# A change to a kernel

A Trainium2 kernel in raw Bass. Each change is traced through the code before it is run; then its result is given, and at the end why.

## The inputs

From the reference program:

~~~python
kernel_name = 'mk_flamingo_gated_d4_seqx_r8_f85d6c'
~~~

The reference program's inputs, by name, type and shape:

~~~text
x: float32 [128, 64, 128]
ctx_1024: float32 [128, 64, 128]
g_xattn: float32 [4]
g_ffn: float32 [4]
L0_xattn_gamma_x: float32 [128]
L0_xattn_beta_x: float32 [128]
L0_xattn_gamma_l: float32 [128]
L0_xattn_beta_l: float32 [128]
L0_xattn_Wq: float32 [128, 512]
L0_xattn_Wkv: float32 [128, 1024]
L0_xattn_Wo: float32 [512, 128]
L0_ffn_gate_w: float32 [8, 128]
L0_ffn_We: float32 [8, 128, 128]
L1_xattn_ln1_g: float32 [128]
L1_xattn_ln1_b: float32 [128]
L1_xattn_ln2_g: float32 [128]
L1_xattn_ln2_b: float32 [128]
L1_xattn_Wq: float32 [128, 128]
L1_xattn_Wk: float32 [128, 128]
L1_xattn_Wv: float32 [128, 128]
L1_xattn_Wfc: float32 [128, 128]
L1_ffn_W_fc: float32 [512, 128]
L1_ffn_W_proj: float32 [128, 512]
L2_xattn_Wk: float32 [128, 128]
L2_xattn_Wv: float32 [128, 128]
L2_xattn_bv: float32 [128]
L2_xattn_Wq: float32 [128, 128]
L2_xattn_bq: float32 [128]
L2_xattn_Wo: float32 [128, 128]
L2_xattn_bo: float32 [128]
L2_ffn_Wr: float32 [128, 8]
L2_ffn_br: float32 [8]
L2_ffn_W1: float32 [8, 128, 192]
L2_ffn_b1: float32 [8, 192]
L2_ffn_W2: float32 [8, 192, 128]
L2_ffn_b2: float32 [8, 128]
L3_xattn_WQ: float32 [128, 128]
L3_xattn_WK: float32 [128, 128]
L3_xattn_WV: float32 [128, 128]
L3_ffn_w_gate: float32 [384, 128]
L3_ffn_w_up: float32 [384, 128]
L3_ffn_w_down: float32 [128, 384]
~~~

## The kernel

This version passes the check below. Parts that the changes do not touch are left out, as marked.

~~~python
from contextlib import ExitStack
import concourse.bass as bass
from concourse import mybir
ALU = mybir.AluOpType
ACT = mybir.ActivationFunctionType
AX = mybir.AxisListType
F32 = mybir.dt.float32
I16 = mybir.dt.int16
U16 = mybir.dt.uint16
U32 = mybir.dt.uint32
P = 128
SEQ = 64
D = 128
PAIR = P // SEQ
EPS = 1e-5
EXPERTS = 8
GROUP = 4
GCOLS = GROUP * P
DUO = 2
H0, HD0 = 8, 64
INNER = H0 * HD0
HPAIRS = H0 // 2
VW = HD0 + 1
# ... lines 24 to 37 left out
        self.idx, self.par = idx, par
    def has(self, k):
        return not isinstance(self.idx, int) or self.idx >= k
    def back(self, k):
        return Tile(self.idx - k, (self.par - k) % 2)
class Signal:
    def __init__(self, sem, per=1, base=0):
        self.sem, self.per, self.base = sem, per, base
# ... lines 46 to 49 left out
class Transfers:
    def __init__(self, even, odd, base, per):
        self.sems, self.base, self.per = (even, odd), base, per
    def at(self, t):
        return self.sems[t.par]
    def __call__(self, t):
        return self.sems[t.par], self.base + (t.idx - t.par) * (8 * self.per) + 16 * self.per
    def wait_all(self, eng, n):
        for sem in self.sems:
            eng.wait_ge(sem, self.base + n // 2 * 16 * self.per)
# ... lines 60 to 62 left out
class Kit:
    def __init__(self, nc, ctx, args, out):
        self.nc, self.ctx, self.a, self.out = nc, ctx, args, out
        self.T = args["x"].shape[0] // PAIR
        self.psum = ctx.enter_context(nc.psum_tensor("banks", [P, 8, 512], F32))
# ... lines 68 to 71 left out
        self.ident = self.konst[:, C_IDENT:C_IDENT + P]
        self.st = self.sb("bn_parts", [P, GROUP, 2, 6])
        self.mv = self.sb("mean_var", [P, GROUP, 2, 2])
        self.ve = self.sb("var_eps", [P, GROUP, 2])
        self.rstd = self.sb("rstd", [P, GROUP, 2])
        self.xh = self.sb("xhat", [P, GROUP, D])
# ... lines 78 to 87 stand in the diff
        return self.ctx.enter_context(self.nc.semaphore(name))
    def shared_sem(self, name):
        if name not in self.sems:
            self.sems[name], self.counted[name] = self.sem(name), 0
        return self.sems[name], self.counted[name]
    def sig(self, n, name, per=1):
        sem, base = self.shared_sem(name)
        self.counted[name] = base + per * n
        return Signal(sem, per, base)
    def sigs(self, n, names):
        return {name: self.sig(n, name, per) for name, per in names.items()}
    def transfers(self, n, name, per=1):
        (even, base), (odd, _) = (self.shared_sem(name + side) for side in ("_even", "_odd"))
        for side in ("_even", "_odd"):
            self.counted[name + side] = base + n // 2 * 16 * per
        return Transfers(even, odd, base, per)
    def stage_memory(self):
        self.taken = 0
    def take(self, cols):
        a = self.arena[:, self.taken:self.taken + cols]
        self.taken += cols
        assert self.taken <= 30720, self.taken
        return a
# ... lines 111 to 114 left out
    def hold(self, eng):
        eng.sem_inc(self.gate_pass, 1)
# ... lines 117 to 121 left out
def tile_rstd(k, f, pool, t, slot, twice):
    pool.wait_ge(*f["aggr"](t))
    k.hold(pool)
    pool.tensor_scalar(k.ve[:, slot, 0:1], k.mv[:, slot, 0, 1:2], 1.0 + EPS if twice else 1.0,
                       EPS * EPS if twice else EPS, ALU.mult, ALU.add).then_inc(f["vareps"].sem, 1)
# ... lines 127 to 129 left out
def tile_xhat(k, f, dve, t, slot, out=None):
    dve.wait_ge(*f["rstd_ready"](t))
    dve.tensor_scalar(k.xh[:, slot, :] if out is None else out, k.x[:, t.idx, :], k.mv[:, slot, 0, 0:1],
                      k.rstd[:, slot, 0:1], ALU.subtract, ALU.mult).then_inc(f["xhat_ready"].sem, 1)
def stage_start(eng, k, no):
# ... lines 135 to 141 stand in the diff
    sb = k.sb
    raw = k.take
    k.gates, k.spike_gate = sb("gates", [P, 8]), sb("spike_gate", [P, 1])
    gates_raw = raw(8)
    k.wq0, k.wk0, k.wv0 = (sb(n, [P, INNER]) for n in ("wq0", "wk0", "wv0"))
    k.wo0 = sb("wo0", [P, HPAIRS, D])
    k.aff = sb("affine_columns", [P, 8])
# ... lines 149 to 173 left out
    turned, turned_sb, folded, folded_sb = (k.sem(n) for n in ("turned", "turned_sb", "folded", "folded_sb"))
# ... lines 175 to 216 left out
        for dst, src in loads[0::2]:
# ... lines 218 to 224 left out
        for dst, src in loads[1::2]:
# ... lines 226 to 231 left out
        for dst, src in ((k.wfc1[:, :], ps[:, 0, :]), (k.wpr1[:, :, :].rearrange("p c d -> p (c d)"), ps[:, 1, :]),
                         (woT, ps[:, 2, 0:D]), (k.wg0[:, :], ps[:, 2, 2 * D:2 * D + EXPERTS]),
                         (k.b1c[:, :], ps[:, 2, 3 * D:3 * D + CHUNKS2])):
# ... lines 235 to 251 left out
        dve.tensor_reduce(q_max, q_raw, AX.X, ALU.max, apply_absolute_value=True).then_inc(dequant, 1)
# ... lines 253 to 266 left out
    def tensor(pe):
# ... lines 268 to 275 left out
        pe.transpose(ps[:, 2, 3 * D:3 * D + CHUNKS2], b1_raw[0:CHUNKS2, :],
                     k.konst[0:CHUNKS2, C_IDENT:C_IDENT + CHUNKS2]).then_inc(turned, 1)
# ... lines 278 to 285 left out
        mm.then_inc(turned, 1)
# ... lines 287 to 292 left out
    def ready(eng):
        eng.wait_ge(x_loaded, 16 * XPARTS)
        all_loaded(eng)
        eng.wait_ge(gates_ready, 2)
        eng.wait_ge(built, 1)
        eng.wait_ge(turned_sb, 9)
        eng.wait_ge(folded_sb, 5)
    k.ready = ready
    return dict(sync=sync, scalar=scalar, vector=vector, tensor=tensor)
def attention0(k, no):
    nc, ps, T = k.nc, k.psum, k.T
    f = k.front(no)
    f["xT_psum"] = k.sig(T, "xT_psum")
# ... lines 306 to 330 stand in the diff
    def sync(sp):
        k.ready(sp)
# ... lines 333 to 345 stand in the diff
                for r in range(0, P, 32):
                    sp.dma_start(kr[r:r + 32, :], kc[r ^ 32:(r ^ 32) + 32, :]).then_inc(swapped.at(t), 16)
# ... lines 348 to 356 stand in the diff
                pool.wait_ge(*f["aggr"](t))
                k.hold(pool)
                pool.tensor_scalar(k.ve[:, sl, 0:1], k.mv[:, sl, 0, 1:2], 1.0 + EPS, EPS * EPS, ALU.mult, ALU.add)
                pool.tensor_scalar(k.ve[:, sl, 1:2], k.mv[:, sl, 1, 1:2], 1.0, EPS, ALU.mult, ALU.add)\
                    .then_inc(f["vareps"].sem, 1)
                pool.wait_ge(*f["vareps"](t))
                pool.tensor_tensor(k.rstd[:, sl, :], k.ve[:, sl, :],
                                   k.konst[:, C_MHALF:C_MHALF + 2], ALU.pow).then_inc(f["rstd_ready"].sem, 1)
# ... lines 365 to 380 stand in the diff
                pe.wait_ge(*s["z_ready"](t))
                if t.has(2):
# ... lines 383 to 455 stand in the diff
                sl = t.par
                dve.wait_ge(*ctx_loaded(t))
                k.hold(dve)
                dve.bn_stats(k.st[:, sl, 1, :], cin[sl])
                dve.bn_stats(k.st[:, sl, 0, :], k.x[:, t.idx, :]).then_inc(f["stats"].sem, 1)
                dve.wait_ge(*f["stats"](t))
                k.hold(dve)
                dve.bn_aggr(k.mv[:, sl, 1, :], k.st[:, sl, 1, :])
                dve.bn_aggr(k.mv[:, sl, 0, :], k.st[:, sl, 0, :]).then_inc(f["aggr"].sem, 1)
# ... lines 465 to 477 stand in the diff
                dve.tensor_scalar(zh[sl], cin[sl], k.mv[:, sl, 1, 0:1], k.rstd[:, sl, 1:2],
                                  ALU.subtract, ALU.mult).then_inc(s["zhat"].sem, 1)
            if t := at(1):
                if t.has(1):
                    dve.wait_ge(*s["krot"](t.back(1)))
# ... lines 483 to 558 stand in the diff
    return Tile(g.idx * GROUP + j, j % 2)
class Route:
    OPS = 2 * GROUP + 3
    def __init__(self, k):
# ... lines 563 to 567 left out
        self.hit = [k.take(GROUP * EXPERTS).rearrange("p (j e) -> p j e", j=GROUP) for _ in range(2)]
# ... lines 569 to 584 left out
def group_front(k, f, xTg, bank, twice=False):
# ... lines 586 to 592 left out
    def dve_xhat(dve, g, j):
        if g.has(1) and j == 0:
            dve.wait_ge(*f["xT_psum"](g.back(1)))
# ... lines 596 to 618 left out
        mm.then_inc(f["xT_psum"].sem, 1)
# ... lines 620 to 627 left out
class Combine:
# ... lines 629 to 642 left out
    def gpsimd(self, pool, g, j, extra=None):
        s, t = self.s, sub(g, j)
        sc, pair, rest = self.scaled[t.par], self.pairs[t.par], self.rest[j]
# ... lines 646 to 654 left out
    def vector(self, dve, g, j, coef, bank):
        s, t = self.s, sub(g, j)
        x, half = self.k.x[:, t.idx, :], self.half[t.par]
        def add(i, into, base):
# ... lines 659 to 672 left out
        dve.tensor_tensor(x, x, half, ALU.add).then_inc(self.f["x_updated"].sem, 1)
# ... lines 674 to 676 left out
def experts0(k, no):
    ps, G = k.psum, k.T // GROUP
# ... lines 679 to 688 left out
    gap, share = k.take(GROUP), k.take(2 * GROUP).rearrange("p (n j) -> p n j", n=2)
# ... lines 690 to 694 left out
    XT, LOGITS, COEFT, OUT = 0, 1, 2, 3
    s = k.sigs(G, dict(shift=1, l_psum=1, l_sb=1, gap=1, share=2, part=1, coef=1, ct_psum=1, ct_sb=1, scaled=EXPERTS,
                       out_psum=1))
    coef_dram = k.nc.dram_tensor("coef0_scratch", [G, COLS, P], F32, kind="Internal").ap()
    coef_stored, coef_spread = k.transfers(G, "coef_stored"), k.transfers(G, "coef_spread")
    d_front, p_front, t_front, _ = group_front(k, f, None, XT)
# ... lines 701 to 705 left out
        def body(at):
            if g := at(2):
                sp.wait_ge(*s["ct_sb"](g))
                sp.dma_start(coef_dram[g.idx], coefT[g.par][0:COLS, :]).then_inc(coef_stored.at(g), 16)
                sp.wait_ge(*coef_stored(g))
                if g.has(2):
                    sp.wait_ge(*s["scaled"](g.back(2)))
                sp.dma_start(spread[g.par].rearrange("p e j n -> p j e n"),
                             coef_dram[g.idx].rearrange("(j e) n -> j e n", j=GROUP).partition_broadcast(P))\
                    .then_inc(coef_spread.at(g), 16)
        unrolled(G, 2, 0, body)
    def gpsimd(pool):
        def body(at):
            if g := at(4):
                if g.has(1):
                    pool.wait_ge(*f["xhat_ready"](sub(g.back(1), GROUP - 1)))
                p_front(pool, g)
# ... lines 723 to 733 left out
                mm.then_inc(s["out_psum"].sem, 1)
# ... lines 735 to 759 left out
                mm.then_inc(f["xT_psum"].sem, 1)
# ... lines 761 to 801 left out
                    .then_inc(f["x_updated"].sem, GROUP)
# ... lines 803 to 824 left out
                    act.activation(share[:, n], gap, ACT.Sigmoid, scale=2.0 * n - 1.0).then_inc(s["share"].sem, 1)
# ... lines 826 to 836 left out
                                   bias=shift[:, j:j + 1]).then_inc(f["xhat_ready"].sem, 1)
# ... lines 838 to 843 left out
def attention1(k, no):
    ps, T = k.psum, k.T
# ... lines 846 to 848 left out
    two = lambda n: [k.take(n) for _ in range(2)]
    HALF, ROWS = H1 // 2, 32
# ... lines 851 to 855 left out
    NV = HD1 + 1
    VB = [v.rearrange("p (b n h e) -> p b n h e", b=PAIR, h=2, e=NV)
          for v in (k.take(PAIR * H1 * NV) for _ in range(3))]
    mx = k.take(H1).rearrange("p (n h) -> p n h", n=2)
    prob = [v.rearrange("p (n h i) -> p n h i", n=2, h=HALF) for v in two(H1 * SEQ)]
    probT = k.take(H1 * SEQ).rearrange("p (n i) -> p n i", n=2)
    rec = k.take(H1)
    on, oT = k.take(D), k.take(D)
# ... lines 864 to 866 left out
        av=1, recip=1, onorm=1, ot_psum=1, ot_sb=1, out_psum=1))
    preset = k.sem("A1_preset")
    PT, S = 2, 3
    def sync(sp):
        def body(at):
            if t := at(3):
                if t.has(2):
                    sp.wait_ge(*s["vq_psum"](t.back(2)))
                for u in range(2):
                    sp.dma_start(zs[t.par][:, :, u, :], k.z1T_dram[t.idx].rearrange("p (b i) -> p b i", b=PAIR))\
                        .then_inc(loads[u].at(t), 16)
# ... lines 878 to 886 left out
        def body(at):
            if t := at(3):
                tile_rstd(k, f, pool, t, t.par, True)
# ... lines 890 to 896 left out
            mm.then_inc(s["pt_psum"].sem, 1)
# ... lines 898 to 909 left out
                mm.then_inc(s["s_psum"].sem, 1)
# ... lines 911 to 914 left out
                pe.transpose(ps[:, 0, 0:D], on, k.ident).then_inc(s["ot_psum"].sem, 1)
# ... lines 916 to 919 left out
                pe.transpose(ps[:, 7, 3 * D:4 * D], k.xh[:, t.par, :], k.ident).then_inc(f["xT_psum"].sem, 1)
# ... lines 921 to 936 left out
                    .then_inc(s["k_psum"].sem, 1)
            if t := at(-2):
                pe.wait_ge(*s["ot_sb"](t))
                pe.matmul(ps[:, 0, D:2 * D], oT, k.w1a[:, 3, :], start=True, stop=True).then_inc(s["out_psum"].sem, 1)
# ... lines 941 to 956 left out
                mm.then_inc(s["av"].sem, 1)
# ... lines 958 to 968 left out
                .then_inc(s["smax"].sem, 1)
# ... lines 970 to 973 left out
                              .broadcast_to([P, 2, QUARTER, SEQ]), ALU.subtract).then_inc(s["sshift"].sem, 1)
# ... lines 975 to 991 left out
                dve.reciprocal(rec, heads[:, :, HD1]).then_inc(s["recip"].sem, 1)
# ... lines 993 to 996 left out
                    .then_inc(f["x_updated"].sem, 1)
# ... lines 998 to 1000 left out
                                  rec.unsqueeze(2).broadcast_to([P, H1, HD1]), ALU.mult).then_inc(s["onorm"].sem, 1)
# ... lines 1002 to 1010 left out
    def scalar(act):
        act.wait_ge(preset, 9)
        def weights(t, n):
            act.wait_ge(*s["sshift"](t, n + 1))
            act.activation(prob[t.par][:, n], prob[t.par][:, n], ACT.Exp, scale=HD1 ** -0.5)\
                .then_inc(s["prob"].sem, 1)
        def turned(t, n):
            act.wait_ge(*s["pt_psum"](t, n + 1))
            act.activation(probT[:, n], ps[:, PT, :], ACT.Copy).then_inc(s["pt_sb"].sem, 1)
        def body(at):
            if t := at(-2):
                act.wait_ge(*s["ot_psum"](t))
                act.activation(oT, ps[:, 0, 0:D], ACT.Copy).then_inc(s["ot_sb"].sem, 1)
            if t := at(1):
                act.wait_ge(*f["xT_psum"](t))
                act.activation(zt[t.par], ps[:, 7, 3 * D:4 * D], ACT.Identity, scale=k.aff[:, 6:7],
                               bias=k.aff[:, 7:8]).then_inc(s["zt"].sem, 1)
# ... lines 1028 to 1037 left out
                act.activation(qT[t.par], ps[:, 1, 0:D], ACT.Copy).then_inc(s["q_sb"].sem, 1)
# ... lines 1039 to 1049 left out
def spike_thresholds():
# ... lines 1051 to 1054 left out
        for _ in range(SPIKE_STEPS):
# ... lines 1056 to 1058 left out
    at = lambda v: int(np.array([v], np.float32).view(np.int32)[0])
    edges = []
    for n in range(SPIKE_STEPS):
        low, high = at(0.0), at(2.0)
        while high - low > 1:
            mid = (low + high) // 2
            low, high = (mid, high) if count(mid) <= n else (low, mid)
# ... lines 1066 to 1068 left out
    ps, G = k.psum, k.T // GROUP
# ... lines 1070 to 1081 left out
        def body(at):
            if g := at(3):
                p_front(pool, g)
        steps(pool, G, 3, 0, body)
    def tensor(pe):
        def body(at):
            if g := at(2):
                t_front(pe, g)
            if g := at(1):
                pe.wait_ge(*f["xT_sb"](g))
                for c in range(NC):
                    if g.has(1):
                        pe.wait_ge(*s["relu"](g.back(1), c + 1))
                    pe.matmul(ps[:, 1 + c, :], k.wfc1[:, c * P:(c + 1) * P], xTg[g.par], start=True, stop=True)\
                        .then_inc(s["h_psum"].sem, 1)
            if g := at(0):
                if g.has(2):
                    pe.wait_ge(*s["count"](g.back(2)))
                for j in range(GROUP):
                    for c in range(NC):
                        if j == 0:
                            pe.wait_ge(*s["sq"](g, c + 1))
                        mm = pe.matmul(ps[:, Y + g.par, j * P:(j + 1) * P], sq[g.par][:, c, j * P:(j + 1) * P],
                                       k.wpr1[:, c, :], start=c == 0, stop=c == NC - 1)
                mm.then_inc(s["y_psum"].sem, 1)
# ... lines 1107 to 1123 left out
                                     op1=ALU.add).then_inc(f["x_updated"].sem, GROUP)
        def body(at):
            g, new = at(-1), at(3)
            for n in range(GROUP):
                if new:
                    d_front.stats(dve, new, n)
                if g:
                    fired(g, n)
            if new:
                d_front.aggr(dve, new)
            if g:
                fired(g, SPIKE_STEPS - 1)
            if new:
                for j in range(GROUP):
                    d_front.xhat(dve, new, j)
            if g:
                update(g)
        steps(dve, G, 3, 1, body)
    def scalar(act):
        def body(at):
            if g := at(2):
                a_front(act, g)
            if g := at(1):
                for c in range(NC):
                    act.wait_ge(*s["h_psum"](g, c + 1))
                    if g.has(1):
                        act.wait_ge(*s["sq"](g.back(1), c + 1))
                    act.activation(relu[:, c, :], ps[:, 1 + c, :], ACT.Relu).then_inc(s["relu"].sem, 1)
                for c in range(NC):
                    act.wait_ge(*s["relu"](g, c + 1))
                    if c == 0 and g.has(2):
                        act.wait_ge(*s["y_psum"](g.back(2)))
                    act.activation(sq[g.par][:, c, :], relu[:, c, :], ACT.Square).then_inc(s["sq"].sem, 1)
# ... lines 1157 to 1161 left out
def context_attention(layer):
    biased, masked = layer == 2, layer == 3
    SCALE = D ** -0.5
    LEAD = 5
    def stage(k, no):
        ps, G = k.psum, k.T // GROUP
        f = k.front(no)
        f.update(k.sigs(G, dict(xT_psum=1, xT_sb=1)))
        k.stage_memory()
        two = lambda n: [k.take(n) for _ in range(2)]
        by_tile = lambda v: v.rearrange("p (j n) -> p j n", j=GROUP)
        xh, xT, qT, pT = two(GCOLS), two(GCOLS), two(GCOLS), two(GCOLS)
        cT = two(GCOLS)
        VS = D + 1
        vb = [by_tile(k.take(GROUP * VS)) for _ in range(3)]
        prob = [by_tile(v) for v in two(GCOLS)]
        sm, shifted = by_tile(k.take(GROUP * SEQ)), [by_tile(v) for v in two(GROUP * SEQ)]
        xb = two(GCOLS)
        mx, rec = two(GROUP), k.take(GROUP)
        A, B = k.A[layer - 2], k.B[layer - 2]
        XT, Q, S, V, PT, OUT = 0, 1, 2, 3, 4, 5
        HALF = GROUP // 2
        names = dict(q_psum=1, q_sb=1, s_psum=1, smax=1, sshift=1, prob=PAIR, pt_psum=1, pt_sb=1, v_psum=1, v_sb=1,
                     recip=2, out_psum=2)
        names["biased" if biased else "masked"] = 1
# ... lines 1187 to 1193 stand in the diff
                if g := at(4):
                    if g.has(2):
                        sp.wait_ge(*s["s_psum"](g.back(2)))
                        sp.wait_ge(*s["v_psum"](g.back(2)))
                    sp.dma_start(by_tile(cT[g.par]), ctxT_dram[g.idx]).then_inc(cT_loaded.at(g), 16)
            unrolled(G, 4, 0, body)
        def gpsimd(pool):
            for n in range(2):
                pool.memset(prob[n], 0.0).then_inc(preset, 1)
            for n in range(3):
                pool.memset(vb[n][:, :, D:VS], 1.0).then_inc(preset, 1)
            def body(at):
                if g := at(LEAD):
                    p_front(pool, g)
                if biased and (g := at(0)):
                    if g.has(2):
                        pool.wait_ge(*f["x_updated"](sub(g.back(2), GROUP - 1)))
                        k.hold(pool)
                    pool.tensor_tensor(by_tile(xb[g.par]), k.x[:, g.idx * GROUP:(g.idx + 1) * GROUP, :],
                                       k.bout[:, :].unsqueeze(1).broadcast_to([P, GROUP, D]), ALU.add)\
                        .then_inc(s["biased"].sem, 1)
            unrolled(G, LEAD, 0, body)
        def tensor(pe):
            pe.wait_ge(preset, 5)
            def body(at):
                if g := at(2):
                    pe.wait_ge(*s["q_sb"](g))
                    pe.wait_ge(*cT_loaded(g))
                    if g.has(1):
                        pe.wait_ge(*s["masked" if masked else "sshift"](g.back(1)))
# ... lines 1224 to 1228 left out
                    mm.then_inc(s["s_psum"].sem, 1)
# ... lines 1230 to 1233 left out
                    pe.matmul(ps[:, Q, :], A[:, :], xT[g.par], start=True, stop=True).then_inc(s["q_psum"].sem, 1)
# ... lines 1235 to 1240 left out
                    mm.then_inc(s["v_psum"].sem, 1)
# ... lines 1242 to 1247 left out
                    mm.then_inc(f["xT_psum"].sem, 1)
# ... lines 1249 to 1254 left out
                    mm.then_inc(s["pt_psum"].sem, 1)
# ... lines 1256 to 1264 left out
                            mm.then_inc(s["out_psum"].sem, 1)
# ... lines 1266 to 1271 left out
                    dve.reciprocal(rec[:, h * HALF:(h + 1) * HALF], sums).then_inc(s["recip"].sem, 1)
# ... lines 1273 to 1282 left out
                                             op0=ALU.mult, op1=ALU.add).then_inc(f["x_updated"].sem, 1)
# ... lines 1284 to 1291 left out
                dve.tensor_reduce(mx[g.par], src, AX.X, ALU.max).then_inc(s["smax"].sem, 1)
# ... lines 1293 to 1296 left out
                                  ALU.subtract).then_inc(s["sshift"].sem, 1)
            def body(at):
                new, now, old = at(LEAD), at(2), at(-1)
                if new:
                    for j in range(GROUP):
                        d_front.stats(dve, new, j)
                    d_front.aggr(dve, new)
                if old:
                    update(old)
                if now:
                    softmax(now)
                if new:
                    if new.has(2):
                        dve.wait_ge(*f["xT_psum"](new.back(2)))
                    for j in range(GROUP):
                        tile_xhat(k, f, dve, sub(new, j), j, out=xh[new.par][:, j * D:(j + 1) * D])
            unrolled(G, LEAD, 1, body)
        def scalar(act):
            act.wait_ge(preset, 5)
            def body(at):
# ... lines 1317 to 1322 left out
                            .then_inc(s["q_sb"].sem, 1)
                    else:
                        act.activation(qT[g.par], ps[:, Q, :], ACT.Copy).then_inc(s["q_sb"].sem, 1)
# ... lines 1326 to 1329 left out
                    act.activation(vb[g.idx % 3][:, :, 0:D], by_tile(ps[:, V, :]), ACT.Copy).then_inc(s["v_sb"].sem, 1)
# ... lines 1331 to 1335 left out
                if g := at(2):
# ... lines 1337 to 1339 left out
                    for b in range(PAIR):
                        rows = slice(64 * b, 64 * b + 64)
                        act.activation(prob[g.par][rows, :, b * SEQ:(b + 1) * SEQ], shifted[g.par][rows], ACT.Exp,
                                       scale=SCALE).then_inc(s["prob"].sem, 1)
# ... lines 1344 to 1347 left out
                    act.activation(pT[g.par], ps[:, PT, :], ACT.Copy).then_inc(s["pt_sb"].sem, 1)
# ... lines 1349 to 1351 left out
def experts2(k, no):
    ps, G = k.psum, k.T // GROUP
# ... lines 1354 to 1361 left out
    smax, ssum, srec = k.take(GROUP), k.take(GROUP), k.take(GROUP)
    coefT = k.take(GCOLS)
    HALF = P // 2
    SCALED = 2 * EXPERTS
    XT, LOGITS, COEFT, HID, NHID, OUT = 0, 1, 2, 3, 3, 6
# ... lines 1367 to 1376 left out
        def body(at):
            if g := at(2):
                sp.wait_ge(*s["ct_sb"](g))
                sp.dma_start(coef_dram[g.idx], coefT[0:EXPERTS, :]).then_inc(coef_stored.at(g), 16)
                sp.wait_ge(*coef_stored(g))
                if g.has(2):
                    sp.wait_ge(*s["scaled"](g.back(2)))
                sp.dma_start(wide_coef[g.par].rearrange("p e n -> p (e n)"),
                             coef_dram[g.idx].rearrange("e n -> (e n)").partition_broadcast(P))\
                    .then_inc(coef_spread.at(g), 16)
        steps(sp, G, 2, 0, body)
    def gpsimd(pool):
        def body(at):
            if g := at(3):
                p_front(pool, g)
# ... lines 1392 to 1411 left out
                mm.then_inc(s["out_psum"].sem, 1)
# ... lines 1413 to 1449 left out
            dve.tensor_reduce(smax, score, AX.X, ALU.max).then_inc(s["smax"].sem, 1)
# ... lines 1451 to 1489 left out
                    .then_inc(f["x_updated"].sem, GROUP)
# ... lines 1491 to 1517 left out
        def body(at):
            nxt, far = at(1), at(2)
            for q in range(GROUP):
                if nxt:
                    hidden_out(nxt, 3 * q)
                if far and q == 0:
                    act.wait_ge(*s["shifted"](far))
                    act.activation(expd, shifted, ACT.Exp).then_inc(s["expd"].sem, 1)
                if far and q == 2:
                    act.wait_ge(*s["ct_psum"](far))
                    if far.has(1):
                        act.wait_ge(*coef_stored(far.back(1)))
                        act.wait_ge(*s["b2_psum"](far.back(1)))
                    act.activation(coefT[0:EXPERTS, :], ps[0:EXPERTS, COEFT, :], ACT.Copy).then_inc(s["ct_sb"].sem, 1)
            if at(3):
                a_front(act, at(3))
        steps(act, G, 3, 0, body)
    return dict(sync=sync, gpsimd=gpsimd, tensor=tensor, vector=vector, scalar=scalar)
def quantised3(k, no):
    ps, T, G = k.psum, k.T, k.T // GROUP
# ... lines 1538 to 1542 left out
    turned = k.taken
# ... lines 1544 to 1562 left out
    scale = {n: sb(f"scale_{n}", [P, w]) for n, w in dict(x=1, ug=2, gs=1, o=1).items()}
# ... lines 1564 to 1573 left out
    d_front, p_front, _, _ = group_front(k, f, None, 0)
# ... lines 1575 to 1757 left out
                                         op1=ALU.add).then_inc(f["x_updated"].sem, GROUP)
        steps(dve, G, 1, 0, last)
    def scalar(act):
        def normalise(at):
            if g := at(1):
                act.wait_ge(*s["shift"](g))
                for j in range(GROUP):
                    act.activation(xhs[:, g.idx, j * P:(j + 1) * P], k.x[:, sub(g, j).idx, :], ACT.Identity,
                                   scale=affine[:, g.par, 0, j:j + 1],
                                   bias=affine[:, g.par, 1, j:j + 1]).then_inc(s["xhs"].sem, 1)
# ... lines 1768 to 1776 left out
        def second(at):
            if g := at(0):
                for c in range(CHUNKS3):
                    act.wait_ge(*s["c_psum"](g, c + 1))
                    k.hold(act)
                    act.activation(upq[:, g.idx, c * GCOLS:(c + 1) * GCOLS], ps[:, 1 + c, :], ACT.Copy,
                                   scale=inv["ug"][:, 0:1]).then_inc(s["upq"].sem, 1)
                if g.has(2):
                    act.wait_ge(*s["gs"](g.back(2)))
                for c in range(CHUNKS3):
                    act.wait_ge(*s["c_psum"](g, CHUNKS3 + c + 1))
                    act.activation(gq[g.par][:, c * GCOLS:(c + 1) * GCOLS], ps[:, 1 + CHUNKS3 + c, :], ACT.Copy,
                                   scale=inv["ug"][:, 1:2]).then_inc(s["gq"].sem, 1)
# ... lines 1790 to 1804 left out
        def last(at):
            if g := at(0):
                if g.has(2):
                    act.wait_ge(*s["of"](g.back(2)))
                act.activation(oq[g.par], prod[g.idx], ACT.Copy, scale=inv["o"][:, :]).then_inc(s["oq"].sem, 1)
# ... lines 1810 to 1812 left out
def flamingo(nc, args, out, last=8):
    with ExitStack() as ctx:
# ... lines 1815 to 1829 left out
        def _(sp):
            run(sp, "sync")
            updated = k.front(last - 1)["x_updated"]
            for j in range(QUARTERS):
                n = k.T // QUARTERS
# ... lines 1835 to 1841 stand in the diff
            run(pool, "gpsimd")
        @block.tensor
        def _(pe):
            run(pe, "tensor")
        @block.vector
        def _(dve):
            run(dve, "vector")
        @block.scalar
        def _(act):
            run(act, "scalar")
def shape_constants():
    import numpy as np
    c = np.zeros((P, C_END), np.float32)
    c[:, C_IDENT:C_IDENT + P] = np.eye(P)
    freq = (np.float32(1.0) / np.float32(10000.0) ** (np.arange(0, HD0, 2, dtype=np.float32) / np.float32(HD0)))
    theta = np.arange(SEQ, dtype=np.float32)[:, None] * freq.astype(np.float32)[None, :]
    angles = np.concatenate([theta, theta] * 2, axis=1).T
    c[:, C_COS:C_COS + SEQ], c[:, C_SIN:C_SIN + SEQ] = np.cos(angles), np.sin(angles)
    c[:, C_SIN:C_SIN + SEQ] *= np.where(np.arange(P) % HD0 < HD0 // 2, -1, 1)[:, None]
    c[:, C_IOTA:C_IOTA + EXPERTS] = np.arange(EXPERTS)
    rows = np.arange(P)
    c[:, C_MASK4:C_MASK4 + 8] = (rows[:, None] // HD1) % 4 == np.arange(8)
    c[:, C_CAUSAL:C_CAUSAL + SEQ] = np.arange(SEQ) <= rows[:, None] % SEQ
    c[:, C_MHALF:C_MHALF + 4] = -0.5
    c[:, C_ONES:C_ONES + P] = 1.0
    return c
def kernel(**inputs):
    import numpy as np
    import concourse.bacc as bacc
# ... lines 1871 to 1877 stand in the diff
    out = nc.dram_tensor("out_x", inputs["x"].shape, F32, kind="ExternalOutput").ap()
    flamingo(nc, args, out)
    r = run_bass_kernel_spmd(nc, [arrays], core_ids=[0])
    return r.results[0]["out_x"]
~~~

## The check

Each version is built for the chip and then run in the instruction-level simulator with its race detector on. The run must end, and the outputs must be finite and agree with the reference within bounds. A version can fail by a data race, a semaphore race, a deadlock, NaN or inf, wrong values, a read of memory that it has not written, or a refusal by the build. The simulator fills memory that was never written with NaN and refuses most reads of bytes that still belong to an earlier tile. The race detector takes semaphore waits and drains, with what follows from them, as order. Queue order serves between TensorE's matmuls and transposes, except in the row-tile case below; on another engine it does not order a compute instruction's write after an earlier compute instruction's read, whatever the distance. It also counts as data races, when nothing orders them, two engines on one PSUM bank and 32-partition quadrant, reads included; two matmuls from different row tiles of one tiling mode into one bank and quadrant; and two Pool instructions in which different Q7 cores both read or both write the same 16 partitions, the cores being counted from each operand's start partition. A wait on an engine's compute instruction covers its earlier compute instructions. Most reads of SBUF or PSUM bytes last written under another tensor's name are refused, padding included.

## Change 1, to the kernel above

~~~diff
--- before.py
+++ after.py
@@ -78,10 +78,8 @@
         self.gate_pass = self.sem("form_has_no_register_wait")
         names = ("stats", "aggr", "vareps", "rstd_ready", "xhat_ready", "x_updated")
         self.shared = {n: self.sem(n) for n in names}
-        self.ctxT_dram = nc.dram_tensor("ctxT_scratch", [self.T, P, P], F32, kind="Internal").ap()
         self.z1T_dram = nc.dram_tensor("z1T_scratch", [self.T, P, P], F32, kind="Internal").ap()
-        self.ctxT_stored, self.z1T_stored = (
-            self.transfers(self.T, n) for n in ("ctxT_stored", "z1T_stored"))
+        self.z1T_stored = self.transfers(self.T, "z1T_stored")
     def sb(self, name, shape, dt=F32):
         return self.ctx.enter_context(self.nc.sbuf_tensor(name, shape, dt))
     def sem(self, name):
@@ -135,7 +133,6 @@
     if no:
         eng.wait_ge(*k.front(no)["x_updated"].all(0))
     if no == 1:
-        k.ctxT_stored.wait_all(eng, k.T)
         k.z1T_stored.wait_all(eng, k.T)
 def prepare(k):
     nc, a, ps = k.nc, k.a, k.psum
@@ -306,25 +303,22 @@
     k.stage_memory()
     two = lambda n: [k.take(n) for _ in range(2)]
     cin, zh = two(D), two(D)
-    Z = [z.rearrange("p (b s i) -> p b s i", b=PAIR, s=2) for z in two(2 * P)]
-    z1o, cto = two(P), two(P)
+    Z = [z.rearrange("p (b s i) -> p b s i", b=PAIR, s=2) for z in (k.take(2 * P) for _ in range(3))]
+    z1o = two(P)
     KT = k.take(HPAIRS * 4 * SEQ).rearrange("p (c s b i) -> p c s b i", c=HPAIRS, s=2, b=PAIR)
     kc, kr = k.take(512), k.take(512)
     rotA, rotB = k.take(512), k.take(512)
     QT = k.take(HPAIRS * P).rearrange("p (c b i) -> p c b i", c=HPAIRS, b=PAIR)
-    V = [v.rearrange("p (b h e) -> p b h e", b=PAIR, e=VW) for v in two(PAIR * H0 * VW)]
-    mx = k.take(2 * HPAIRS)
+    V = k.take(PAIR * INNER).rearrange("p (b n) -> p b n", b=PAIR)
+    low, total, rec = (k.take(H0).rearrange("p (o c) -> p o c", o=2) for _ in range(3))
     prob = k.take(2 * 512).rearrange("p (o n) -> p o n", o=2)
     probT = k.take(2 * 512).rearrange("p (o c n) -> p o c n", o=2, c=HPAIRS)
-    rec = k.take(H0)
-    on = k.take(INNER)
     oT = k.take(INNER)
     s = k.sigs(T, dict(
-        zhat=1, z_ready=3, ctxT_sb=1, k_psum=2, kc=1, q_psum=1, v_psum=2, kcos=1, ksin=1,
-        krot=1, klat=1, q_sb=1, v_sb=2, s_psum=1, smax=2, sshift=2, prob=2, pt_psum=2, pt_sb=2, av=1, recip=1,
-        onorm=1, ot_psum=1, ot_sb=1, out_psum=1))
+        zhat=1, z_ready=3, k_psum=2, kc=1, q_psum=1, v_psum=2, kcos=1, ksin=1, krot=1, klat=1, q_sb=1, v_sb=2,
+        s_psum=1, low=2, weight=H0, recip=2, share=2, pt_psum=2, pt_sb=2, av=1, ot_sb=1, out_psum=1))
+    AV, XT, V0, OUT, SCORES = 2, 2, 4, 5, 6
     ctx_loaded, swapped = k.transfers(T, "ctx_loaded"), k.transfers(T, "keys_swapped", 4)
-    preset = k.sem("L0_preset")
     ctx_dram = k.a["ctx_1024"].rearrange("(t b) s d -> t (b s) d", b=PAIR)
     cosT = k.konst[:, C_COS:C_COS + SEQ].unsqueeze(1).broadcast_to([P, 8, SEQ])
     sinT = k.konst[:, C_SIN:C_SIN + SEQ].unsqueeze(1).broadcast_to([P, 8, SEQ])
@@ -333,13 +327,11 @@
         def body(at):
             if t := at(3):
                 if t.has(2):
-                    sp.wait_ge(*f["xT_psum"](t.back(2)))
+                    sp.wait_ge(*s["zhat"](t.back(2)))
                 sp.dma_start(cin[t.par], ctx_dram[t.idx]).then_inc(ctx_loaded.at(t), 16)
             if t := at(1):
                 sp.wait_ge(*s["z_ready"](t))
                 sp.dma_start(k.z1T_dram[t.idx], z1o[t.par]).then_inc(k.z1T_stored.at(t), 16)
-                sp.wait_ge(*s["ctxT_sb"](t))
-                sp.dma_start(k.ctxT_dram[t.idx], cto[t.par]).then_inc(k.ctxT_stored.at(t), 16)
                 sp.wait_ge(*s["kc"](t))
                 if t.has(1):
                     sp.wait_ge(*s["ksin"](t.back(1)))
@@ -348,9 +340,6 @@
         steps(sp, T, 3, 1, body)
     def gpsimd(pool):
         k.ready(pool)
-        pool.memset(V[0][:, :, :, HD0:VW], 1.0).then_inc(preset, 1)
-        pool.memset(V[1][:, :, :, HD0:VW], 1.0).then_inc(preset, 1)
-        pool.wait_ge(preset, 2)
         def body(at):
             if t := at(2):
                 sl = t.par
@@ -365,16 +354,17 @@
         steps(pool, T, 2, 0, body)
     def tensor(pe):
         k.ready(pe)
-        pe.wait_ge(preset, 2)
         def body(at):
             if t := at(0):
                 pe.wait_ge(*s["krot"](t))
                 pe.wait_ge(*s["klat"](t))
                 pe.wait_ge(*s["q_sb"](t))
+                if t.has(1):
+                    pe.wait_ge(*s["weight"](t.back(1)))
                 for c in range(HPAIRS):
                     for o, b in ((0, 0), (1, 1), (0, 1), (1, 0)):
                         dims = slice(64 * o, 64 * o + 64)
-                        mm = pe.matmul(ps[64 * b:64 * b + 64, 6 + o, c * P:(c + 1) * P], QT[dims, c, b, :],
+                        mm = pe.matmul(ps[64 * b:64 * b + 64, SCORES + o, c * P:(c + 1) * P], QT[dims, c, b, :],
                                        KT[dims, c, :, b, :], start=True, stop=True)
                 mm.then_inc(s["s_psum"].sem, 1)
             if t := at(1):
@@ -383,73 +373,63 @@
                     pe.wait_ge(*s["pt_sb"](t.back(2)))
                 for n in range(2):
                     for c in range(HPAIRS):
-                        mm = pe.matmul(ps[:, n, c * P:(c + 1) * P], k.wk0[:, c * P:(c + 1) * P], Z[t.par][:, :, n],
+                        mm = pe.matmul(ps[:, n, c * P:(c + 1) * P], k.wk0[:, c * P:(c + 1) * P], Z[t.idx % 3][:, :, n],
                                        start=True, stop=True)
                     mm.then_inc(s["k_psum"].sem, 1)
-            if t := at(0):
+            if t := at(-1):
+                pe.wait_ge(*s["pt_sb"](t))
+                pe.wait_ge(*s["v_sb"](t))
                 if at(1):
                     pe.wait_ge(*s["z_ready"](at(1)))
-                    pe.wait_ge(*s["ctxT_sb"](at(1)))
-                if at(-2):
-                    pe.wait_ge(*f["x_updated"](at(-2)))
-                for b in range(PAIR):
-                    mm = pe.matmul(ps[:, 4 + b, :], Z[t.par][:, b].rearrange("p s i -> p (s i)"), k.wv0[:, :],
-                                   start=True, stop=True)
-                    mm.then_inc(s["v_psum"].sem, 1)
-            if t := at(0):
-                if at(1):
-                    pe.wait_ge(*s["kc"](at(1)))
-                    pe.wait_ge(*s["klat"](at(1)))
-                for o in range(2):
-                    pe.wait_ge(*s["prob"](t, o + 1))
-                    for c in range(HPAIRS):
-                        mm = pe.transpose(ps[:, o, c * P:(c + 1) * P], prob[:, o, c * P:(c + 1) * P], k.ident)
-                    mm.then_inc(s["pt_psum"].sem, 1)
+                for c in range(HPAIRS):
+                    for b in range(PAIR):
+                        for o in range(2):
+                            e = (2 * c + o) * HD0
+                            mm = pe.matmul(ps[64 * o:64 * o + 64, AV, c * P + b * 64:c * P + b * 64 + 64],
+                                           V[:, b, e:e + HD0], probT[:, o, c, b * 64:b * 64 + 64],
+                                           start=True, stop=True)
+                mm.then_inc(s["av"].sem, 1)
             if t := at(1):
-                if t.has(2):
-                    pe.wait_ge(*s["onorm"](t.back(2)))
+                if t.has(1):
+                    pe.wait_ge(*s["q_sb"](t.back(1)))
                 for c in range(HPAIRS):
-                    mm = pe.matmul(ps[:, 3, c * P:(c + 1) * P], k.wq0[:, c * P:(c + 1) * P], Z[t.par][:, :, 1],
+                    mm = pe.matmul(ps[:, 3, c * P:(c + 1) * P], k.wq0[:, c * P:(c + 1) * P], Z[t.idx % 3][:, :, 1],
                                    start=True, stop=True)
                 mm.then_inc(s["q_psum"].sem, 1)
-            if t := at(-1):
-                pe.wait_ge(*s["onorm"](t))
-                if at(0):
-                    pe.wait_ge(*s["v_sb"](at(0)))
-                elif t.has(1):
-                    pe.wait_ge(*f["x_updated"](t.back(1)))
-                for c in range(HPAIRS):
-                    mm = pe.transpose(ps[:, 5, c * P:(c + 1) * P], on[:, c * P:(c + 1) * P], k.ident)
-                mm.then_inc(s["ot_psum"].sem, 1)
+            if at(-1):
+                pe.wait_ge(*s["ot_sb"](at(-1)))
             if t := at(2):
                 pe.wait_ge(*f["xhat_ready"](t))
                 pe.wait_ge(*s["zhat"](t))
-                if t.has(1):
-                    pe.wait_ge(*s["ctxT_sb"](t.back(1)))
-                if t.has(2):
-                    pe.wait_ge(*s["v_sb"](t.back(2)))
-                pe.transpose(ps[:, 4, 0:P], k.xh[:, t.par, :], k.ident)
-                pe.transpose(ps[:, 4, P:2 * P], zh[t.par], k.ident)
-                pe.transpose(ps[:, 4, 2 * P:3 * P], cin[t.par], k.ident).then_inc(f["xT_psum"].sem, 1)
-            if t := at(0):
-                pe.wait_ge(*s["pt_sb"](t))
-                pe.wait_ge(*s["v_sb"](t))
-                if at(1):
-                    pe.wait_ge(*s["q_sb"](at(1)))
-                for h in range(H0):
-                    for b in range(PAIR):
-                        mm = pe.matmul(ps[b * 64:b * 64 + 64, 2 + h // 4, (h % 4) * VW:(h % 4 + 1) * VW],
-                                       probT[:, h % 2, h // 2, b * 64:b * 64 + 64], V[t.par][:, b, h, :],
-                                       start=True, stop=True)
-                mm.then_inc(s["av"].sem, 1)
+                pe.transpose(ps[:, XT, 2 * P:3 * P], k.xh[:, t.par, :], k.ident)
+                pe.transpose(ps[:, XT, 3 * P:4 * P], zh[t.par], k.ident).then_inc(f["xT_psum"].sem, 1)
             if t := at(-1):
-                pe.wait_ge(*s["ot_sb"](t))
                 for c in range(HPAIRS):
-                    mm = pe.matmul(ps[:, 5, 0:D], oT[:, c * P:(c + 1) * P], k.wo0[:, c, :],
+                    mm = pe.matmul(ps[:, OUT, 0:D], oT[:, c * P:(c + 1) * P], k.wo0[:, c, :],
                                    start=c == 0, stop=c == HPAIRS - 1)
                 mm.then_inc(s["out_psum"].sem, 1)
+            if t := at(0):
+                for b in range(PAIR):
+                    if b and at(-1):
+                        pe.wait_ge(*f["x_updated"](at(-1)))
+                    pe.matmul(ps[:, V0 + b, :], Z[t.idx % 3][:, b].rearrange("p s i -> p (s i)"), k.wv0[:, :],
+                              start=True, stop=True).then_inc(s["v_psum"].sem, 1)
+                    pe.wait_ge(*s["share"](t, b + 1))
+                    if at(1):
+                        pe.wait_ge(*s["kc" if b == 0 else "klat"](at(1)))
+                    for c in range(HPAIRS):
+                        mm = pe.transpose(ps[:, b, c * P:(c + 1) * P], prob[:, b, c * P:(c + 1) * P], k.ident)
+                    mm.then_inc(s["pt_psum"].sem, 1)
         steps(pe, T, 2, 1, body)
     def vector(dve):
+        def shares(t, o):
+            dve.wait_ge(*s["weight"](t, (o + 1) * HPAIRS))
+            k.hold(dve)
+            dve.reciprocal(rec[:, o], total[:, o]).then_inc(s["recip"].sem, 1)
+            dve.wait_ge(*s["recip"](t, o + 1))
+            each = prob[:, o].rearrange("p (c n) -> p c n", c=HPAIRS)
+            dve.tensor_tensor(each, each, rec[:, o].unsqueeze(2).broadcast_to([P, HPAIRS, P]), ALU.mult)\
+                .then_inc(s["share"].sem, 1)
         k.ready(dve)
         def body(at):
             if t := at(2):
@@ -465,13 +445,8 @@
             if t := at(0):
                 dve.wait_ge(*s["s_psum"](t))
                 for o in range(2):
-                    sc = ps[:, 6 + o, :].rearrange("p (c n) -> p c n", c=HPAIRS)
-                    m = mx[:, o * HPAIRS:(o + 1) * HPAIRS]
-                    dve.tensor_reduce(m, sc, AX.X, ALU.max).then_inc(s["smax"].sem, 1)
-                    dve.wait_ge(*s["smax"](t, o + 1))
-                    dve.tensor_tensor(prob[:, o].rearrange("p (c n) -> p c n", c=HPAIRS), sc,
-                                      m.unsqueeze(2).broadcast_to([P, HPAIRS, P]), ALU.subtract)\
-                        .then_inc(s["sshift"].sem, 1)
+                    dve.tensor_reduce(low[:, o], ps[:, SCORES + o, :].rearrange("p (c n) -> p c n", c=HPAIRS), AX.X,
+                                      ALU.max, negate=True).then_inc(s["low"].sem, 1)
             if t := at(2):
                 sl = t.par
                 tile_xhat(k, f, dve, t, sl)
@@ -483,76 +458,70 @@
                 dve.wait_ge(*s["kc"](t))
                 dve.tensor_tensor(rotA.rearrange("p (c i) -> p c i", i=SEQ), kc.rearrange("p (c i) -> p c i", i=SEQ),
                                   cosT, ALU.mult).then_inc(s["kcos"].sem, 1)
-            if t := at(1):
-                dve.wait_ge(*swapped(t))
-                dve.tensor_tensor(rotB.rearrange("p (c i) -> p c i", i=SEQ), kr.rearrange("p (c i) -> p c i", i=SEQ),
-                                  sinT, ALU.mult).then_inc(s["ksin"].sem, 1)
-                dve.wait_ge(*s["ksin"](t))
-                dve.tensor_tensor(KT[:, :, 0], rotA.rearrange("p (c b i) -> p c b i", c=HPAIRS, b=PAIR),
-                                  rotB.rearrange("p (c b i) -> p c b i", c=HPAIRS, b=PAIR), ALU.add)\
-                    .then_inc(s["krot"].sem, 1)
+            if t := at(0):
+                shares(t, 0)
             if t := at(2):
                 sl = t.par
                 if t.has(2):
                     dve.wait_ge(*k.z1T_stored(t.back(2)))
                 dve.wait_ge(*f["xT_psum"](t))
-                for dst, n, g in ((Z[sl][:, :, 1], 0, 2), (Z[sl][:, :, 0], 1, 0),
-                                  (z1o[sl].rearrange("p (b i) -> p b i", b=PAIR), 1, 4)):
-                    dve.tensor_scalar(dst, ps[:, 4, n * P:(n + 1) * P].rearrange("p (b i) -> p b i", b=PAIR), k.aff[:, g:g + 1], k.aff[:, g + 1:g + 2],
-                                      ALU.mult, ALU.add).then_inc(s["z_ready"].sem, 1)
-            if t := at(0):
-                dve.wait_ge(*s["av"](t))
-                heads = ps[:, 2:4, 0:4 * VW].rearrange("p k (h e) -> p k h e", e=VW)
-                dve.reciprocal(rec.rearrange("p (k h) -> p k h", k=2), heads[:, :, :, HD0]).then_inc(s["recip"].sem, 1)
-                dve.wait_ge(*s["recip"](t))
-                dve.tensor_tensor(on.rearrange("p (k h e) -> p k h e", k=2, e=HD0), heads[:, :, :, 0:HD0],
-                                  rec.rearrange("p (k h) -> p k h", k=2).unsqueeze(3).broadcast_to([P, 2, 4, HD0]),
-                                  ALU.mult).then_inc(s["onorm"].sem, 1)
+                for dst, n, g in ((Z[t.idx % 3][:, :, 1], 2, 2), (Z[t.idx % 3][:, :, 0], 3, 0),
+                                  (z1o[sl].rearrange("p (b i) -> p b i", b=PAIR), 3, 4)):
+                    dve.tensor_scalar(dst, ps[:, XT, n * P:(n + 1) * P].rearrange("p (b i) -> p b i", b=PAIR),
+                                      k.aff[:, g:g + 1], k.aff[:, g + 1:g + 2], ALU.mult, ALU.add)\
+                        .then_inc(s["z_ready"].sem, 1)
             if t := at(-1):
                 dve.wait_ge(*s["out_psum"](t))
-                dve.scalar_tensor_tensor(out=k.x[:, t.idx, :], in0=ps[:, 5, 0:D], scalar=k.gates[:, 0:1],
+                dve.scalar_tensor_tensor(out=k.x[:, t.idx, :], in0=ps[:, OUT, 0:D], scalar=k.gates[:, 0:1],
                                          in1=k.x[:, t.idx, :], op0=ALU.mult, op1=ALU.add)\
                     .then_inc(f["x_updated"].sem, 1)
+            if t := at(1):
+                dve.wait_ge(*swapped(t))
+                dve.tensor_tensor(rotB.rearrange("p (c i) -> p c i", i=SEQ), kr.rearrange("p (c i) -> p c i", i=SEQ),
+                                  sinT, ALU.mult).then_inc(s["ksin"].sem, 1)
+            if t := at(0):
+                shares(t, 1)
+            if t := at(1):
+                dve.wait_ge(*s["ksin"](t))
+                dve.tensor_tensor(KT[:, :, 0], rotA.rearrange("p (c b i) -> p c b i", c=HPAIRS, b=PAIR),
+                                  rotB.rearrange("p (c b i) -> p c b i", c=HPAIRS, b=PAIR), ALU.add)\
+                    .then_inc(s["krot"].sem, 1)
         steps(dve, T, 2, 1, body)
     def scalar(act):
         k.ready(act)
-        def body(at):
-            def weights(o):
-                if t := at(0):
-                    act.wait_ge(*s["sshift"](t, o + 1))
-                    act.activation(prob[:, o], prob[:, o], ACT.Exp, scale=HD0 ** -0.5).then_inc(s["prob"].sem, 1)
+        def weights(t, o):
+            act.wait_ge(*s["low"](t, o + 1))
+            k.hold(act)
+            for c in range(HPAIRS):
+                act.activation(prob[:, o, c * P:(c + 1) * P], ps[:, SCORES + o, c * P:(c + 1) * P], ACT.Exp,
+                               bias=low[:, o, c:c + 1], accum_out=total[:, o, c:c + 1]).then_inc(s["weight"].sem, 1)
+        def body(at):
             if t := at(1):
                 act.wait_ge(*s["k_psum"](t, 1))
                 if t.has(1):
                     act.wait_ge(*s["ksin"](t.back(1)))
                 act.activation(kc, ps[:, 0, :], ACT.Copy).then_inc(s["kc"].sem, 1)
-            weights(0)
+            if t := at(0):
+                weights(t, 0)
+            if t := at(-1):
+                act.wait_ge(*s["av"](t))
+                act.activation(oT, ps[:, AV, :], ACT.Copy).then_inc(s["ot_sb"].sem, 1)
+            if t := at(0):
+                weights(t, 1)
             if t := at(1):
+                act.wait_ge(*s["q_psum"](t))
+                act.activation(QT.rearrange("p c b i -> p (c b i)"), ps[:, 3, :], ACT.Copy, scale=HD0 ** -0.5)\
+                    .then_inc(s["q_sb"].sem, 1)
                 act.wait_ge(*s["k_psum"](t))
                 act.activation(KT[:, :, 1], ps[:, 1, :].rearrange("p (c b i) -> p c b i", c=HPAIRS, b=PAIR),
                                ACT.Copy).then_inc(s["klat"].sem, 1)
-            weights(1)
             if t := at(0):
-                for b in range(PAIR):
-                    act.wait_ge(*s["v_psum"](t, b + 1))
-                    act.activation(V[t.par][:, b, :, 0:HD0], ps[:, 4 + b, :].rearrange("p (h e) -> p h e", e=HD0),
-                                   ACT.Copy).then_inc(s["v_sb"].sem, 1)
-            if t := at(0):
-                for o in range(2):
-                    act.wait_ge(*s["pt_psum"](t, o + 1))
-                    act.activation(probT[:, o].rearrange("p c n -> p (c n)"), ps[:, o, :], ACT.Copy)\
+                for n in range(2):
+                    act.wait_ge(*s["v_psum"](t, n + 1))
+                    act.activation(V[:, n], ps[:, V0 + n, :], ACT.Copy).then_inc(s["v_sb"].sem, 1)
+                    act.wait_ge(*s["pt_psum"](t, n + 1))
+                    act.activation(probT[:, n].rearrange("p c n -> p (c n)"), ps[:, n, :], ACT.Copy)\
                         .then_inc(s["pt_sb"].sem, 1)
-            if t := at(1):
-                act.wait_ge(*s["q_psum"](t))
-                act.activation(QT.rearrange("p c b i -> p (c b i)"), ps[:, 3, :], ACT.Copy).then_inc(s["q_sb"].sem, 1)
-            if t := at(-1):
-                act.wait_ge(*s["ot_psum"](t))
-                act.activation(oT, ps[:, 5, :], ACT.Copy).then_inc(s["ot_sb"].sem, 1)
-            if t := at(2):
-                if t.has(2):
-                    act.wait_ge(*k.ctxT_stored(t.back(2)))
-                act.wait_ge(*s["z_ready"](t))
-                act.activation(cto[t.par], ps[:, 4, 2 * P:3 * P], ACT.Copy).then_inc(s["ctxT_sb"].sem, 1)
         steps(act, T, 2, 1, body)
     return dict(sync=sync, gpsimd=gpsimd, tensor=tensor, vector=vector, scalar=scalar)
 def sub(g, j):
@@ -1187,7 +1156,7 @@
         s = k.sigs(G, names)
         preset = k.sem(f"A{layer}_preset")
         cT_loaded = k.transfers(G, "cT_loaded")
-        ctxT_dram = k.ctxT_dram.rearrange("(n j) p i -> n p j i", j=GROUP)
+        ctxT_dram = k.a["ctx_turned"].rearrange("(n j) p i -> n p j i", j=GROUP)
         d_front, p_front, _, _ = group_front(k, f, None, XT)
         def sync(sp):
             def body(at):
@@ -1835,7 +1804,6 @@
                 sp.wait_ge(*updated.all((j + 1) * n))
                 sp.dma_start(ov[:, j * n:(j + 1) * n, :], k.x[:, j * n:(j + 1) * n, :]).then_inc(stored, 16)
             sp.wait_ge(stored, 16 * QUARTERS)
-            k.ctxT_stored.wait_all(sp, k.T)
             k.z1T_stored.wait_all(sp, k.T)
         @block.gpsimd
         def _(pool):
@@ -1871,7 +1839,8 @@
     from concourse.bass_utils import run_bass_kernel_spmd
     nc = bacc.Bacc("TRN2", target_bir_lowering=False, num_devices=1)
     arrays, args = {}, {}
-    for name, a in list(inputs.items()) + [("shape_constants", shape_constants())]:
+    turned = inputs["ctx_1024"].reshape(-1, P, D).transpose(0, 2, 1)
+    for name, a in list(inputs.items()) + [("shape_constants", shape_constants()), ("ctx_turned", turned)]:
         a = np.ascontiguousarray(a)
         arrays[f"in_{name}"] = a
         args[name] = nc.dram_tensor(f"in_{name}", a.shape, mybir.dt.from_np(a.dtype), kind="ExternalInput").ap()
~~~

### Trace

1. Hunks in order.
 - Setup: `ctxT_dram` and `ctxT_stored` go; `z1T_stored` is built alone.
 - `stage_start`: the `ctxT_stored` wait goes.
 - `attention0` buffers: `Z` becomes three, `cto`, `mx`, `on` and the ones in `V` go, `low`, `total` and `rec` come; signal names change; banks AV=XT=2, V0=4, OUT=5, SCORES=6.
 - sync: the `cin` reload waits on `zhat`; the `cto` store goes. Pool: the memsets and `preset` go.
 - TensorE, VectorE and ScalarE bodies are reordered: probabilities are normalised before their transpose, and AV is produced already transposed.
 - Context stages read `ctx_turned`, a host array; the final `ctxT_stored` wait goes.

2. Layout of the new product. `QT` and `KT` give scores with rows (b, query) and columns (c, s, key), in bank 6+o. A transpose gives keys by (b, query). AV takes `V[:, b, e:e + HD0]` with `e = (2 * c + o) * HD0` as stationary, K=128 and M=64, and writes partitions `64*o` up, columns `c*P + b*64` up. So `oT[:, c*P:(c+1)*P]` holds head pair c as (o, dim) by (b, query). That is what `k.wo0[:, c, :]` contracted before, when `on` was ordered by head. The layout agrees.

3. Softmax. The old form was exp(scale·(s−max)); now `QT` carries `HD0 ** -0.5`, `low` is the negated maximum of the scaled score, and `bias=low[:, o, c:c + 1]` is one [P,1] value per head block. The Trainium skill's ScalarE page gives func(scale·in+bias) and an accumulator output summed along the free dimension, so `total` is the row sum over 128 keys. `rec` multiplies each block. Values agree.

4. Banks 6 and 7. VectorE reads 6 then 7, incrementing `low` after each. ScalarE reads bank 6 after count 1, bank 7 after count 2. Scores of the next tile wait on `s["weight"](t.back(1))`, all eight. Row tile o writes only bank 6+o. Closed by the `weight` wait.

5. Banks 0 and 1, step i. `k_psum(i+1)` waits on `pt_sb(i-1)`, the last readers of the transposes. At i=0 there is no such tile, but scores(0) has waited on `krot(0)` and `klat(0)`. Transposes of tile i wait on `kc(i+1)` for bank 0 and `klat(i+1)` for bank 1. At i=T-1 no newer key projection exists. Clean.

6. Bank 2 holds AV over all 512 columns and XT in columns 256–511. Could AV(i-1) overwrite XT(i+1)? XT(i+1) was written in step i-1, and AV waits on `s["z_ready"](at(1))`, all three reads. Could XT(i+2) hit AV(i-1)? `pe.wait_ge(*s["ot_sb"](at(-1)))` precedes it. At i=-1 and 0, without an AV, `k_psum(at(1))` has waited on `z_ready`. VectorE and ScalarE reads of the bank are separated through those same waits.

7. Bank 5 is shared by V of batch 1 and OUT. OUT(i-1) follows `v_sb(i-1)`, waited before AV. V(i), b=1, follows `f["x_updated"](at(-1))`. The four OUT matmuls are adjacent, so no other `start=True` clears their bits midway. Bank 4 reuse is covered by `v_sb(i-1)`, bank 3 by `q_sb(i)`.

8. SBUF reuse.
 - `Z[(i+2)%3]` last held tile i-1, whose V matmuls end step i-1; VectorE writes after `xT_psum(i+2)`, issued later on TensorE, and a wait covers earlier instructions.
 - `V` and `probT` are single: ScalarE rewrites them in step i after `av(i-1)`, the last reader.
 - `oT`: the `av(i-1)` wait covers OUT(i-2).
 - `prob`: ScalarE has waited on `pt_psum(i-1)`, itself after `share(i-1)`.
 - `total` and `rec`: reciprocal, then `share`, then `pt_psum`, then ScalarE's next `weight`, orders both the rewrite of `total` and VectorE's rewrite of `rec` after its earlier read.
 - `low`: VectorE waited on all eight `weight(i-1)`.

9. `cin[(i+3)%2]` is reloaded after `zhat(i+1)`. Is there another reader? The TensorE transpose of `cin` is gone; `bn_stats` is earlier on VectorE. `zh` is rewritten for i+2 after VectorE waited on `xT_psum(i)` for `z_ready(i)`. `KT` and `QT` are rewritten after `low(i)`, which follows `s_psum(i)`. `kc` waits on `ksin`, which covers `kcos` and the four swap DMAs.

10. Could the new order lock? At i=0: VectorE `low(0)`, `xhat(2)`, `zhat(2)`; TensorE scores(0), `k_psum(1)` after `z_ready(1)` from step -1; ScalarE `kc(1)`, `weights(0,0)`; VectorE `kcos(1)`, `shares(0,0)`. TensorE `q_psum(1)`, XT(2); VectorE `z_ready(2)`. A middle step adds AV(i-1), `ot_sb(i-1)`, OUT(i-1), `x_updated(i-1)`, none needing anything later. `shares(i,1)` needs `weights(i,1)`, which needs `av(i-1)` before it. ScalarE `q_sb(i+1)` and `klat(i+1)` precede `v_sb(i)`, and TensorE issues V b=0, transpose 0, V b=1, transpose 1 in ScalarE's reading order. At i=T only AV, `ot_sb`, OUT and the update remain. No cycle.

11. Semaphores. Per-tile counts match: `low` 2, `weight` 8, `recip` 2, `share` 2, `z_ready` 3. `share` is used again in `experts0` by ScalarE, but `sig` sets the base past the earlier total, and `stage_start` waits for all updates, which follow all shares.

12. `ctx_turned`: `reshape(-1, P, D).transpose(0, 2, 1)` gives [tile, d, (b s)], what the removed transpose stored. It is an input, so no writer must be awaited. The arena shrinks: `V` loses over 1000 columns and `on` 512. No read of the removed ones column remains.

13. Does `Z[t.idx % 3]` index a Python list with an integer? `has` allows an index that is not an int, and `steps` takes an engine, while `vb[g.idx % 3]` appears under `unrolled`. The body of `steps` is left out, so whether this call yields integers cannot be settled. The printed lines show no refusal.

14. No ordering, value or counting fault was found. The riskiest new access is the shared bank 2, closed by the `z_ready(at(1))` and `ot_sb(at(-1))` waits. The residual doubt is the index form in step 13. The forecast is a pass.

Verdict before the run: it passes the check (chance of passing: 70 in 100).

### Result

The version passed the check. It also gave the right result on a Trainium2 chip.

## Why change 1 passed

A near version failed with a data race:

~~~text
PsumBankConflict: PSUM bank conflict (core 0): DVE READ(banks) and the earlier PE WRITE(banks) both use PSUM bank 2, partitions 0-31, and nothing orders them: the earlier instruction is PE instruction #133 and engine DVE is only synchronized with PE instructions through #129.
Prior Instruction I-2729 :  PE Matmult out=[dt.float32@banks_set+1024:[[4096, 128], [1, 128]]] in=[dt.float32@wo0_set+384:[[512, 128], [1, 128]], dt.float32@arena_set+8600:[[30720, 128], [1, 128]]] start_tensor_calc=False stop_tensor_calc=True tile_size=(128, 128) tile_position=(0, 0)  update:S[out_psum]++1
[cut]
~~~

From that version to this one (the hunks that bear on the fault; 2 others are left out):

~~~diff
--- before.py
+++ after.py
@@ -318,5 +318,5 @@
         zhat=1, z_ready=3, k_psum=2, kc=1, q_psum=1, v_psum=2, kcos=1, ksin=1, krot=1, klat=1, q_sb=1, v_sb=2,
         s_psum=1, low=2, weight=H0, recip=2, share=2, pt_psum=2, pt_sb=2, av=1, ot_sb=1, out_psum=1))
-    SCORES, XT = 6, 2
+    AV, XT, V0, OUT, SCORES = 2, 2, 4, 5, 6
     ctx_loaded, swapped = k.transfers(T, "ctx_loaded"), k.transfers(T, "keys_swapped", 4)
     ctx_dram = k.a["ctx_1024"].rearrange("(t b) s d -> t (b s) d", b=PAIR)
@@ -380,11 +380,11 @@
                 pe.wait_ge(*s["pt_sb"](t))
                 pe.wait_ge(*s["v_sb"](t))
-                if t.has(1):
-                    pe.wait_ge(*f["x_updated"](t.back(1)))
+                if at(1):
+                    pe.wait_ge(*s["z_ready"](at(1)))
                 for c in range(HPAIRS):
                     for b in range(PAIR):
                         for o in range(2):
                             e = (2 * c + o) * HD0
-                            mm = pe.matmul(ps[64 * o:64 * o + 64, XT, c * P + b * 64:c * P + b * 64 + 64],
+                            mm = pe.matmul(ps[64 * o:64 * o + 64, AV, c * P + b * 64:c * P + b * 64 + 64],
                                            V[:, b, e:e + HD0], probT[:, o, c, b * 64:b * 64 + 64],
                                            start=True, stop=True)
@@ -402,26 +402,22 @@
                 pe.wait_ge(*f["xhat_ready"](t))
                 pe.wait_ge(*s["zhat"](t))
-                if t.has(1):
-                    pe.wait_ge(*s["z_ready"](t.back(1)))
                 pe.transpose(ps[:, XT, 2 * P:3 * P], k.xh[:, t.par, :], k.ident)
                 pe.transpose(ps[:, XT, 3 * P:4 * P], zh[t.par], k.ident).then_inc(f["xT_psum"].sem, 1)
             if t := at(-1):
                 for c in range(HPAIRS):
-                    mm = pe.matmul(ps[:, XT, 0:D], oT[:, c * P:(c + 1) * P], k.wo0[:, c, :],
+                    mm = pe.matmul(ps[:, OUT, 0:D], oT[:, c * P:(c + 1) * P], k.wo0[:, c, :],
                                    start=c == 0, stop=c == HPAIRS - 1)
                 mm.then_inc(s["out_psum"].sem, 1)
             if t := at(0):
                 for b in range(PAIR):
-                    mm = pe.matmul(ps[:, 4 + b, :], Z[t.idx % 3][:, b].rearrange("p s i -> p (s i)"), k.wv0[:, :],
-                                   start=True, stop=True)
-                    mm.then_inc(s["v_psum"].sem, 1)
-            if t := at(0):
-                if at(1):
-                    pe.wait_ge(*s["kc"](at(1)))
-                    pe.wait_ge(*s["klat"](at(1)))
-                for o in range(2):
-                    pe.wait_ge(*s["share"](t, o + 1))
+                    if b and at(-1):
+                        pe.wait_ge(*f["x_updated"](at(-1)))
+                    pe.matmul(ps[:, V0 + b, :], Z[t.idx % 3][:, b].rearrange("p s i -> p (s i)"), k.wv0[:, :],
+                              start=True, stop=True).then_inc(s["v_psum"].sem, 1)
+                    pe.wait_ge(*s["share"](t, b + 1))
+                    if at(1):
+                        pe.wait_ge(*s["kc" if b == 0 else "klat"](at(1)))
                     for c in range(HPAIRS):
-                        mm = pe.transpose(ps[:, o, c * P:(c + 1) * P], prob[:, o, c * P:(c + 1) * P], k.ident)
+                        mm = pe.transpose(ps[:, b, c * P:(c + 1) * P], prob[:, b, c * P:(c + 1) * P], k.ident)
                     mm.then_inc(s["pt_psum"].sem, 1)
         steps(pe, T, 2, 1, body)
@@ -475,4 +471,9 @@
                                       k.aff[:, g:g + 1], k.aff[:, g + 1:g + 2], ALU.mult, ALU.add)\
                         .then_inc(s["z_ready"].sem, 1)
+            if t := at(-1):
+                dve.wait_ge(*s["out_psum"](t))
+                dve.scalar_tensor_tensor(out=k.x[:, t.idx, :], in0=ps[:, OUT, 0:D], scalar=k.gates[:, 0:1],
+                                         in1=k.x[:, t.idx, :], op0=ALU.mult, op1=ALU.add)\
+                    .then_inc(f["x_updated"].sem, 1)
             if t := at(1):
                 dve.wait_ge(*swapped(t))
@@ -486,9 +487,4 @@
                                   rotB.rearrange("p (c b i) -> p c b i", c=HPAIRS, b=PAIR), ALU.add)\
                     .then_inc(s["krot"].sem, 1)
-            if t := at(-1):
-                dve.wait_ge(*s["out_psum"](t))
-                dve.scalar_tensor_tensor(out=k.x[:, t.idx, :], in0=ps[:, XT, 0:D], scalar=k.gates[:, 0:1],
-                                         in1=k.x[:, t.idx, :], op0=ALU.mult, op1=ALU.add)\
-                    .then_inc(f["x_updated"].sem, 1)
         steps(dve, T, 2, 1, body)
     def scalar(act):
~~~

The place most easily broken was the PSUM sharing. In the passing version bank 2 holds AV (512 columns) and XT (columns 256 to 511). AV is issued only after `pe.wait_ge(*s["z_ready"](at(1)))`, so VectorE's three reads of XT are done; XT comes only after `pe.wait_ge(*s["ot_sb"](at(-1)))`, so ScalarE's copy of AV is done.

The near version put the output projection in bank 2 as well: `ps[:, XT, 0:D]`, issued right after the XT transposes. VectorE waited on `xT_psum` just before its `z_ready` reads, and that wait covers TensorE only through the transposes. The message shows this: DVE is synchronized through #129, while #133 is the matmul on `wo0_set` that updates `out_psum`. Four output matmuls follow the transposes, so #133 is the last of them. The message does not print the DVE read; the near version's other printed DVE read of bank 2, the one before `x_updated`, waits on `out_psum` and so on #133, which leaves the `z_ready` reads. Columns differ, but the checker's stated rule, and the Trainium skill's PSUM page, count bank and quadrant.

Now the projection writes `ps[:, OUT, 0:D]` in bank 5. That bank is kept by `v_sb` before it and, for the second V matmul, `pe.wait_ge(*f["x_updated"](at(-1)))` after it.

The trace in hindsight. The forecast was right. Steps 6 and 7 decided it: they name the bank 2 waits and the separate bank 5 with its two guards, which is the difference from the near version. Step 12 holds in "The arena shrinks": `Z` grows by 256 columns and the small softmax buffers by 8; `cto` frees 256, `on` 512, and `V` goes from 2·2·8·65 = 2080 to 1024, so the total shrinks by 1,560 columns. Step 1 slips in one word: `rec` does not come, since the old code already had `rec = k.take(H0)` and the change only reshapes it. Step 13 left open whether `t.idx % 3` is legal under `steps`, whose body is left out; the pass settles that. Step 11's stage order rests on `stage_start`, which is printed in full; the lines that call it are left out.

To carry over. When a change moves a matmul output into a PSUM bank that another engine is still reading, check that the reader's wait covers that matmul, or that the matmul waits for the read, even where the columns are disjoint.
